# A change to a kernel

A Trainium2 kernel in raw Bass. Each change is traced through the code before it is run; then its result is given, and at the end why.

## The inputs

From the reference program:

~~~python
kernel_name = 'mk_gnn_resnorm_d4_gnn_r32_69cb88'
~~~

The reference program's inputs, by name, type and shape:

~~~text
x: float32 [3125, 128]
src: int32 [103125]
dst: int32 [103125]
edge_weight: float32 [103125]
L0_gnn_weight: float32 [128, 128]
L0_gnn_b: float32 [128]
L1_gnn_W: float32 [128, 128]
L1_gnn_att_src: float32 [4, 32]
L1_gnn_att_dst: float32 [4, 32]
L1_gnn_gat_bias: float32 [128]
L1_gnn_skip_W: float32 [128, 128]
L1_gnn_skip_b: float32 [128]
L1_gnn_ln_g: float32 [128]
L1_gnn_ln_b: float32 [128]
L2_gnn_Wq: float32 [128, 128]
L2_gnn_Wk: float32 [128, 128]
L2_gnn_Wv: float32 [128, 128]
L2_gnn_Wo: float32 [128, 128]
L3_gnn_w1_l: float32 [128, 256]
L3_gnn_w1_r: float32 [128, 256]
L3_gnn_b1: float32 [256]
L3_gnn_w2_l: float32 [256, 128]
L3_gnn_w2_r: float32 [256, 128]
L3_gnn_b2: float32 [128]
~~~

## The kernel

This version passes the check below. Parts that the changes do not touch are left out, as marked.

~~~python
from contextlib import ExitStack
import concourse.bass as bass
from concourse import mybir
F32 = mybir.dt.float32
BF16 = mybir.dt.bfloat16
I32 = mybir.dt.int32
I16 = mybir.dt.int16
ALU = mybir.AluOpType
ACT = mybir.ActivationFunctionType
AX_X = mybir.AxisListType.X
P = 128
N = 3125
D = 128
E = 103125
NT = -(-N // P)
NP = NT * P
REST = N - (NT - 1) * P
BANK = 512
CW = 400
NCW = NP // CW
HALF = NP // 2
HB = NCW // 2
UN = 5
HEADS = 4
PAIR = 64
C = D // HEADS
# ... lines 27 to 36 left out
LAPS = 4 * (NP // (4 * WD * LW))
# ... lines 38 to 43 left out
UNROLL = 4
EARLY = 2
# ... lines 46 to 51 left out
FULL_NODES = (NT - 1) * (C + 1)
# ... lines 53 to 106 left out
def edge_tables(nc, k):
    with ExitStack() as ctx:
# ... lines 109 to 113 left out
        BW = BT * P
# ... lines 115 to 145 left out
        end = sb("end", [P, WT])
        crowd = sb("crowd", [P, WT])
        first = sb("first", [P, WT])
        more = sb("more", [P, WT])
        past = sb("past", [P, WT])
        before = sb("before", [P, WT])
        nought = sb("nought", [P, 2 * (NP - ROWS) * NP // P])
        ps = ctx.enter_context(nc.psum_tensor("ps_tab", [P, 8, BANK], F32))
# ... lines 154 to 169 left out
        def _(sp):
# ... lines 171 to 184 left out
            sp.dma_start(k.X[0:REST, NT - 1, :], k.x[(NT - 1) * P:N, :]).then_inc(x_in, 16)
# ... lines 186 to 242 left out
        def _(dve):
# ... lines 244 to 269 left out
            def place(b):
# ... lines 271 to 285 left out
            def unpack_near(b):
                cols = slice(b * BW, (b + 1) * BW)
# ... lines 288 to 308 left out
            dve.wait_ge(summed, 1)
# ... lines 310 to 313 left out
        def _(pe):
# ... lines 315 to 348 left out
            pe.matmul(ps[:, 1, 16:16 + WT - 1], wrap[:], start[:, 1:WT], start=False, stop=True,
                      skip_group_check=True).then_inc(shifted, 1)
# ... lines 351 to 356 left out
            for q in range(1, WT):
                last = pe.matmul(ps[:, 1, 32 + q:32 + WT], ones[:], more[:, 0:WT - q], start=False, stop=True,
                                 skip_group_check=True)
            last.then_inc(summed, 1)
# ... lines 361 to 364 left out
        def _(act):
# ... lines 366 to 373 left out
            act.activation(pair[:, :, :, 1], ew[:], ACT.Copy).then_inc(ew_ready, 1)
            for v, column in ((0, k.col_ids), (1, k.col_weight)):
                act.wait_ge(cols_turned, v + 1)
                act.activation(column[:, 0:4 * P], ps[:, 2 + 2 * v, :], ACT.Copy).then_inc(cols_taken, 1)
                act.activation(column[:, 4 * P:ECOL], ps[:, 3 + 2 * v, 0:ECOL - 4 * P], ACT.Copy).then_inc(cols_taken, 1)
# ... lines 379 to 382 left out
            for b in range(BATCHES):
                cols = slice(b * BW, (b + 1) * BW)
# ... lines 385 to 389 left out
                act.activation(weight[:, cols], ps[:, 7, 0:BW], ACT.Copy).then_inc(taken, 1)
                act.wait_ge(turned, 2 * b + 2)
                act.activation(ids[:, cols], ps[:, 6, 0:BW], ACT.Copy).then_inc(taken, 1)
            flat_out(2, k.before)
def build_matrices(nc, k):
    with ExitStack() as ctx:
# ... lines 396 to 406 left out
        ps = ctx.enter_context(nc.psum_tensor("bm_ps", [P, 8, BANK], F32))
# ... lines 408 to 420 left out
        PIECES = (LAPS // UNROLL - 1) // EARLY
# ... lines 422 to 430 left out
        def each_crowded(eng, work, prepare=None, conclude=None):
# ... lines 432 to 489 left out
        def _(pe):
            pe.sem_inc(used, RING)
            pe.sem_inc(copied, 4)
            def products(lap, u, nth):
                def place(i, plane):
# ... lines 495 to 521 left out
        def _(act):
# ... lines 523 to 527 left out
            def copy_out(lap, u, nth):
                act.wait_ge(used, lap + (RING + 1))
                for h in range(2):
                    bank = BANKS * u + HALF_BANKS * h
                    act.wait_ge(stored[u][h], nth * 16 + 16)
                    act.activation(stage[:, u, HALF_LW * h:HALF_LW * (h + 1)].rearrange("p (b w) v c -> p b (w v c)", b=HALF_BANKS),
                                   ps[0:KEYS, bank:bank + HALF_BANKS, 0:PER_BANK * WIDE], ACT.Copy).then_inc(copied, 1)
# ... lines 535 to 547 left out
            def reload_early():
                for t in range(EARLY):
                    act.wait_ge(k.early_in[t], PIECES * 16)
# ... lines 551 to 558 left out
        def _(sp):
# ... lines 560 to 565 left out
            def load_early(t, n):
                sp.dma_start(k.pair[:, t, bass.ds(n * PIECE, PIECE)].rearrange("p (t h l) -> p t h l", t=1, l=SL),
                             k.weight_rs[:, t:t + 1, bass.ds(n * (HI // PIECES), HI // PIECES)]).then_inc(k.early_in[t], 16)
            with sp.Fori(0, 1) as some:
                four_laps(store, some)
            for t in range(EARLY):
                with sp.Fori(1 + t * PIECES, 1 + (t + 1) * PIECES) as some:
                    four_laps(store, some)
                    load_early(t, some - (1 + t * PIECES))
# ... lines 575 to 577 left out
def tile_columns(t, width=D, per_bank=4):
    return t // per_bank, (t % per_bank) * width
def flat(ps, columns=NP):
# ... lines 581 to 583 left out
def hold(eng, sem, value, held):
    eng.wait_ge(sem, value)
    eng.sem_inc(held, 1)
class Chain:
    def __init__(self, eng, sem):
        self.eng, self.sem, self.n = eng, sem, 0
    def step(self, ins):
        self.n += 1
        ins.then_inc(self.sem, 1)
        self.eng.wait_ge(self.sem, self.n)
# ... lines 594 to 601 left out
def gcn_gat_rows(nc, k, heads, cols, e, count):
    with ExitStack() as ctx:
# ... lines 604 to 607 left out
        TWO = 2
        WIDE = TWO * P
        SUPERS = -(-NT // TWO)
        LAST = SUPERS - 1
        RINGS = 6
# ... lines 613 to 618 stand in the diff
        GROUPS = ((0, 12), (12, 20), (20, 25))
        PLACES = (((0, 0, 3), (1, 3, 3), (2, 6, 3), (3, 9, 3)), ((4, 12, 3), (5, 15, 3), (6, 18, 2)),
                  ((7, 20, 3), (3, 23, 2)))
        TURNED = ((0, 12), (12, 25))
# ... lines 623 to 639 left out
        att = e_flat[:, UN * D:(UN + 2) * D].rearrange("p (s h c) -> p s h c", s=2, c=C)
        mixed = e_flat[:, (UN + 2) * D:(UN + 4) * D].rearrange("p (s h c) -> p s h c", s=2, c=C)
# ... lines 642 to 654 left out
        node = sb("gr_node", [P, TWO, TWO * (C + 1)])
        ps = ctx.enter_context(nc.psum_tensor("gr_ps", [P, 8, BANK], F32))
# ... lines 657 to 664 left out
        (set_up, looped, masked, bests, small, ranged, turned, raised, weighed, summed, drained, joined, kept, turned_n,
# ... lines 666 to 670 left out
        node_stored = [sem(f"gr_node_stored{i}") for i in range(TWO)]
# ... lines 672 to 674 left out
        both = k.ident[0:ROWS, :].rearrange("p (q c) -> p q c", c=PAIR)[:, :, 0:C + 1]
        def need(eng, what, value):
            if not isinstance(value, int) or value > 0:
                eng.wait_ge(what, value)
        def is_super(g, which):
            return isinstance(g, int) and g == which
        def width(g):
            return 1 if is_super(g, LAST) else TWO
        def slot(g, h):
            return h % TWO if is_super(g, LAST) else 0
        def places(g, h):
            first = slot(g, h) * P
            return slice(first, first + (REST if is_super(g, LAST) else WIDE))
        def rows(g):
# ... lines 689 to 700 stand in the diff
            if h < TWO:
                return g, h + TWO
            return (None if is_super(g, LAST) else g + 1), h - TWO
        def counts_done(g):
            return g * 5 + (2 * width(g) + 1)
        @block.sync
        def _(sp):
            def load(g, j):
                load_rows(sp, count[:, j, :], k.count_rs, g * TWO + j).then_inc(loaded[j], 16)
            def store_node(g, h):
                n = TWO * (C + 1)
                hold(sp, kept, g * HEADS + (h + 1), held_sp)
                sp.dma_start(k.node_d[:, h, bass.ds(g * (TWO * (C + 1)), n)], node[:, h % TWO, 0:n]
                             ).then_inc(node_stored[h % TWO], 16)
            def super_tile(g):
                if not is_super(g, 0):
                    store_node(g - 1, HEADS - 1)
                if is_super(g, LAST):
                    for i in range(TWO):
                        sp.wait_ge(node_stored[i], LAST * TWO * 16)
                    sp.dma_start(count[:, 1, 0:HEADS * FULL_NODES].rearrange("p (h c) -> p h c", h=HEADS), k.node_d
                                 ).then_inc(nodes_in, 16)
                hold(sp, turned_n, counts_done(g), held_sp)
                hold(sp, masked, g * TWO + width(g), held_sp)
                if not is_super(g, LAST):
                    for j in range(width(g + 1)):
                        load(g + 1, j)
                hold(sp, taken_n, counts_done(g), held_sp)
                w = width(g) * P
                sp.dma_start(counts_out[:, :, bass.ds(g * WIDE, w)], count_t[:, :, 0:w]).then_inc(stored, 16)
                if not is_super(g, LAST):
                    for h in range(HEADS - 1):
                        store_node(g, h)
# ... lines 734 to 740 left out
            load(0, 0)
            load(0, 1)
            sp.dma_start(k.skip_w[:], k.L1_gnn_skip_W).then_inc(next_in, 16)
            for n, v in enumerate((k.L1_gnn_gat_bias, k.L1_gnn_skip_b, k.L1_gnn_ln_g, k.L1_gnn_ln_b)):
# ... lines 745 to 751 stand in the diff
        def _(pool):
            pool.memset(big[:], BIG).then_inc(set_up, 1)
# ... lines 754 to 759 stand in the diff
                    pool.wait_ge(gcn_used, t + (1 - UN))
                    pool.tensor_copy(left[:, u, :].unsqueeze(1), k.X[:, bass.ds(t, 1), :]).then_inc(gcn_left, 1)
            def super_tile(g):
                for j in range(width(g)):
                    pool.wait_ge(loaded[j], g * 16 + 16)
                    own = count[:, j, bass.ds((g * TWO + j) * P, P)]
                    pool.tensor_tensor(own, own, k.ident[:], ALU.add).then_inc(looped, 1)
            super_tile(0)
# ... lines 768 to 770 left out
            with pool.Fori(TWO, LAST - 1) as g:
                super_tile(g)
            super_tile(LAST - 1)
            super_tile(LAST)
        @block.tensor
        def _(pe):
            def gcn_sums():
                def add_tile(u, tile):
                    for b in range(NCW):
                        last = pe.matmul(ps[:, b, 0:CW], left[:, u, :], tile[:, b * CW:(b + 1) * CW],
                                         start=False, stop=True, skip_group_check=True)
# ... lines 782 to 811 left out
            def mix(n):
# ... lines 813 to 815 left out
                        pe.wait_ge(heads_out, 1)
                    for i in range(tiles):
                        last = pe.matmul(ps[:, b, i * WIDTH:(i + 1) * WIDTH], XT[:, (first + i) * P:(first + i + 1) * P],
                                         mixing[:], start=True, stop=True)
# ... lines 820 to 839 stand in the diff
                first, blocks = ((0, CUT), (CUT, CUT), (2 * CUT, 1))[part]
                for j in range(width(g)):
                    for s in range(blocks):
                        bank = 0 if part == 2 else 3 * j + s // 4
# ... lines 844 to 850 left out
            def first_counts(g):
                pe.wait_ge(looped, g * TWO + width(g))
                need(pe, raised, g * (HEADS * PIECES))
                turn_counts(g, 0)
            def other_counts(g):
                pe.wait_ge(raised, g * (HEADS * PIECES) + PIECES)
                turn_counts(g, 1)
            def last_counts(g):
                pe.wait_ge(taken_n, g * 5 + (width(g) + 1))
                turn_counts(g, 2)
            def gather(g, h, s):
                for j in range(width(g)):
                    c = (slot(g, h) + j) * P
                    last = pe.matmul(ps[j * PAIR:j * PAIR + C + 1, 7, 0:rows(g)], heads[:, h, s, :], e[:, s, c:c + rows(g)],
                                     start=s == 0, stop=s == NT - 1, skip_group_check=True)
                return last
            def gather_first(g, h):
                u = g * HEADS + h
                pe.wait_ge(weighed, u * 2 + 1)
                need(pe, drained, u)
                for s in range(CUT):
                    gather(g, h, s)
            def gather_chunk(g, h, i):
                if i == RINGS:
                    pe.wait_ge(weighed, (g * HEADS + h) * 2 + 2)
                for s in range(i * BLOCKS, min(NT, (i + 1) * BLOCKS)):
                    last = gather(g, h, s)
                if i == PIECES - 1:
                    last.then_inc(summed, 1)
            def join(g, h):
                u = g * HEADS + h
                pe.wait_ge(drained, u + 1)
                need(pe, kept, u)
                pe.matmul(ps[:, 6, 0:TWO * (C + 1)], out_t[0:ROWS, :], both, start=True, stop=True
                          ).then_inc(joined, 1)
            def super_tile(g):
                for h in range(HEADS):
                    g0, h0 = (g, h - 1) if h else (g - 1, HEADS - 1)
                    before = h > 0 or not is_super(g, 0)
                    for i in range(RINGS):
                        turn_piece(g, h, i)
                    for i in range(RINGS, PIECES):
# ... lines 893 to 899 stand in the diff
                    if before:
                        join(g0, h0)
# ... lines 902 to 907 stand in the diff
                else:
                    pe.wait_ge(rows_kept, rows_parts(h - 1) + n + 1)
                first, end = GROUPS[n]
                for t in range(first, end, PER_BANK):
# ... lines 912 to 924 left out
            def turn_rows(h, half):
                for t in range(*TURNED[half]):
                    b, c = tile_columns(t)
                    last = pe.transpose(ps[:, b, c:c + P], cols[:, h, t:t + 1].to_broadcast([P, P]), k.ident[:])
# ... lines 929 to 964 left out
            turn_rows(2, 1)
            pe.wait_ge(rows_kept, rows_parts(2) + 1)
            turn_rows(3, 0)
            pe.wait_ge(rows_kept, rows_parts(3))
# ... lines 969 to 980 stand in the diff
                act.wait_ge(looped, g * TWO + (j + 1))
                need(act, bests, g * (2 * HEADS) - (1 - j))
                act.activation(closed[:, j], count[:, j], ACT.Relu, scale=-BIG, bias=big[:]).then_inc(masked, 1)
            def power(g, h, i):
                act.wait_ge(turned, (g * HEADS + h) * PIECES + (i + 1))
# ... lines 986 to 992 stand in the diff
                    need(act, stored, g * 16)
                    need(act, weighed, g * (2 * HEADS) - 1)
                else:
                    need(act, weighed, g * (2 * HEADS))
                w = width(g)
                for j in range(w if part < 2 else 1):
                    act.wait_ge(turned_n, g * 5 + (part * w + j + 1))
                    if part < 2:
                        act.activation(count_t[:, part * CUT:(part + 1) * CUT, j * P:(j + 1) * P],
                                       ps[:, 3 * j:3 * j + 3, :].rearrange("p b (s c) -> p (b s) c", c=P), ACT.Copy
                                       ).then_inc(taken_n, 1)
                    else:
                        act.activation(count_t[:, 2 * CUT, 0:w * P], ps[:, 0, 0:w * P], ACT.Copy).then_inc(taken_n, 1)
            def drain(g, h):
# ... lines 1007 to 1020 stand in the diff
                    before = h > 0 or not is_super(g, 0)
                    for i in range(PIECES):
                        power(g, h, i)
                    if before:
                        drain(g0, h0)
# ... lines 1026 to 1038 stand in the diff
                act.activation(src_rows[:, h, cut], flat(ps)[:, cut], ACT.Copy).then_inc(rows_kept, 1)
            def take_early(j):
                act.wait_ge(turned_n, j + 1)
                for bank, banks, s in EARLY_BANKS[j]:
                    last = act.activation(count_t[:, s:s + banks * PER_BANK, j * P:(j + 1) * P],
                                          ps[:, bank:bank + banks, :].rearrange("p b (s c) -> p (b s) c", c=P), ACT.Copy)
                last.then_inc(taken_n, 1)
            def keep_turned(h, half):
                cut = slice(TURNED[half][0] * P, TURNED[half][1] * P)
                act.wait_ge(rows_made, rows_parts(h) + half + 1)
                act.activation(src_rows[:, h, cut], flat(ps)[:, cut], ACT.Copy, scale=4.0).then_inc(rows_kept, 1)
            def take_sums(piece):
                cut = slice(2 * piece * CW, 2 * (piece + 1) * CW)
                act.activation(agg[:, cut].rearrange("p (b c) -> p b c", c=CW), ps[:, 2 * piece:2 * piece + 2, 0:CW],
                               ACT.Copy).then_inc(sums_by_act, 1)
            def deviate(n):
                tiles = slice(*GROUPS[n])
                act.wait_ge(var_ready, n + 1)
                act.activation(norm.root[:, tiles], norm.var[:, tiles], ACT.Sqrt, scale=1.0 / D, bias=eps[:]
                               ).then_inc(root_ready, 1)
            def take_x(n):
                first, end = GROUPS[n]
                act.wait_ge(x_turned, n + 1)
                act.activation(XT[:, first * P:end * P], flat(ps)[:, first * P:end * P], ACT.Copy).then_inc(xt_out, 1)
            def take_heads(n):
                act.wait_ge(headed, n + 1)
                for b, first, tiles in PLACES[n]:
                    own = slice(first, first + tiles)
                    mixed = ps[:, b, 0:tiles * WIDTH].rearrange("p (s w) -> p s w", w=WIDTH)
                    act.activation(heads[:, :, own, 0:C].rearrange("p h s c -> p s h c"),
                                   mixed[:, :, 0:D].rearrange("p s (h c) -> p s h c", c=C), ACT.Copy)
                    last = act.activation(cols[:, :, own].rearrange("p k s -> p s k"), mixed[:, :, D:WIDTH], ACT.Copy)
                last.then_inc(heads_out, 1)
            act.dma_start(gcn_w[:], k.L0_gnn_weight).then_inc(weights_in, 16)
            act.dma_start(gcn_bias[:], k.L0_gnn_b.rearrange("(p a) -> p a", a=1)).then_inc(weights_in, 16)
            act.dma_start(mixing[:, 0:D], k.L1_gnn_W).then_inc(weights_in, 16)
# ... lines 1075 to 1081 stand in the diff
            act.activation(out_t[:, 0:1], eps[:], ACT.Sqrt)
            act.wait_ge(gcn_used, NT)
            take_sums(0)
            take_sums(2)
            for b in range(NCW):
                act.wait_ge(layered, b + 1)
                act.activation(HT[:, b * CW:(b + 1) * CW], ps[:, b, 0:CW], ACT.Relu, bias=gcn_bias[:]).then_inc(rectified, 1)
            mask(0, 0)
            deviate(0)
            take_early(0)
            mask(0, 1)
# ... lines 1093 to 1103 left out
            for n in range(len(GROUPS)):
                take_heads(n)
            for h in range(BY_PRODUCT, HEADS):
                for half in range(2):
                    keep_turned(h, half)
# ... lines 1109 to 1117 stand in the diff
                cut = slice(2 * piece * CW, 2 * (piece + 1) * CW)
                dve.tensor_copy(agg[:, cut].rearrange("p (b c) -> p b c", c=CW), ps[:, 2 * piece:2 * piece + 2, 0:CW]
                                ).then_inc(sums_by_dve, 1)
            def add_x(n):
                first, end = GROUPS[n]
                dve.wait_ge(turned_h, -(-end // PER_BANK))
                steps.step(dve.tensor_tensor(T[:, first:end], tiles_of(ps)[:, first:end], k.X[:, first:end], ALU.add))
            def measure(n):
                first, end = GROUPS[n]
                own = slice(first, end)
# ... lines 1128 to 1136 left out
            def scale(n):
                first, end = GROUPS[n]
                own = slice(first, end)
# ... lines 1140 to 1147 left out
            def best(g, h, j):
                if is_super(g, 0):
                    hold(dve, rows_kept, rows_parts(h + 1), held)
                hold(dve, masked, g * TWO + (j + 1), held)
                done = g * (2 * HEADS) + (width(g) * h + j)
                if not isinstance(done, int) or done:
                    hold(dve, bests, done, held)
                n = columns(g)
                dve.tensor_tensor_reduce(out=unread[:, 0:n], in0=src_rows[:, h, 0:n],
                                         in1=closed[:, j, 0:n], scale=1.0, scalar=FLOOR, op0=ALU.subtract, op1=ALU.max,
                                         accum_out=best_u[:, h % TWO, j:j + 1]).then_inc(bests, 1)
            def level(g, pair):
                w = width(g)
                hs = slice(TWO * pair, TWO * pair + TWO)
                at = bass.ds(g * TWO, w)
                minus_d = cols[:, HEADS + TWO * pair:HEADS + TWO * pair + TWO, at]
                shifts = cols[:, 2 * HEADS:4 * HEADS, at].rearrange("p (k h) s -> p k h s", k=2)[:, :, hs]
                bound = under[:, :, 0:w]
                done = (g * TWO + pair) * 2
# ... lines 1167 to 1170 left out
                dve.wait_ge(small, done + 1)
                dve.scalar_tensor_tensor(bound, bound, 0.2, bound, ALU.mult, ALU.min).then_inc(small, 1)
                dve.wait_ge(small, done + 2)
                dve.tensor_tensor(bounds_u[:, :, hs, 0:w], bound.unsqueeze(1).to_broadcast([P, 2, TWO, w]), shifts, ALU.add
                                  ).then_inc(levelled, 1)
            def slot_free(g, h):
                return 1 if is_super(g, LAST) and h else 0
            def span(g, h):
                u = g * HEADS + h
                need(dve, turned, (u - slot_free(g, h)) * PIECES)
                dve.wait_ge(levelled, g * TWO + (h // TWO + 1))
                n = columns(g)
                for j in range(width(g)):
                    last = dve.tensor_scalar(r[:, slot(g, h) + j, 0:n], src_rows[:, h, 0:n], bounds_u[:, 1, h, j:j + 1],
                                             bounds_u[:, 0, h, j:j + 1], ALU.add, ALU.max)
                last.then_inc(ranged, 1)
            def weigh(g, h, first, last):
                part = e[:, first:last, places(g, h)]
                dve.scalar_tensor_tensor(part, part, 1.0, count_t[:, first:last, places(g, 0)], ALU.min, ALU.mult
                                         ).then_inc(weighed, 1)
            def weigh_first(g, h):
                dve.wait_ge(raised, (g * HEADS + h) * PIECES + RINGS)
                if h == 0:
                    dve.wait_ge(taken_n, g * 5 + width(g))
                weigh(g, h, 0, CUT)
            def weigh_rest(g, h):
                dve.wait_ge(raised, (g * HEADS + h) * PIECES + PIECES)
                if h == 0:
                    dve.wait_ge(taken_n, counts_done(g))
                weigh(g, h, CUT, NT)
            def add_own(g):
                for j in range(TWO):
                    dve.wait_ge(loaded[j], g * 16 + 16)
                    own = count[:, j, (g * TWO + j) * P:(g * TWO + j + 1) * P]
                    dve.tensor_tensor(own, own, k.ident[:], ALU.add).then_inc(looped, 1)
            def first_super():
                for h in range(TWO):
                    for j in range(TWO):
                        best(0, h, j)
                level(0, 0)
                span(0, 0)
                best(0, 2, 0)
                best(0, 2, 1)
# ... lines 1214 to 1230 stand in the diff
                best(1, 1, 1)
                level(1, 0)
            def super_tile(g):
                for h in range(HEADS):
                    span(g, h)
                    if h:
                        weigh_rest(g, h - 1)
                    else:
                        weigh_rest(g - 1, HEADS - 1)
                    g2, h2 = next_best(g, h)
                    best(g2, h2, 0)
                    if not h % TWO:
                        weigh_first(g, h)
                    if width(g2) > 1:
                        best(g2, h2, 1)
                    if h % TWO:
                        weigh_first(g, h)
                        level(g2, h2 // TWO)
            steps = Chain(dve, normed)
            dve.wait_ge(weights_in, 5 * 16)
            for s in range(2):
                last = dve.tensor_tensor(mixed[:, s], mixing[:, 0:D].rearrange("p (h c) -> p h c", c=C), att[:, s], ALU.mult
# ... lines 1253 to 1274 left out
            with dve.Fori(1, LAST - 1) as g:
                super_tile(g)
            super_tile(LAST - 1)
            span(LAST, 0)
            weigh_rest(LAST - 1, HEADS - 1)
            best(LAST, 2, 0)
            span(LAST, 1)
# ... lines 1282 to 1301 stand in the diff
            return ctx.enter_context(nc.sbuf_tensor(name, shape, dt))
        def sem(name):
            return ctx.enter_context(nc.semaphore(name))
        RING = 4
        PIECES = ((4, 0, 4), (5, 4, 4), (6, 8, 4), (4, 12, 4), (5, 16, 4), (6, 20, 4), (4, 24, 1))
        NPIECE = len(PIECES)
        FREE_AT = (0, 0, 0, 1, 2, 3, 4)
        LAPS = NT // RING - 1
# ... lines 1310 to 1342 left out
        node = ring[3][:, 0:HEADS * FULL_NODES].rearrange("p (h t c) -> p h t c", h=HEADS, c=C + 1)
        ps = ctx.enter_context(nc.psum_tensor("ar_ps", [P, 8, BANK], F32))
        loaded = [sem(f"ar_loaded{u}") for u in range(RING)]
        (big_set, left_ready, masked, scored, bounds, bounded, raised, weighed, turned, taken, summed, kept,
# ... lines 1347 to 1359 left out
        def each_tile_of(eng, step, first=0):
# ... lines 1361 to 1368 left out
        def _(sp):
# ... lines 1370 to 1377 left out
            with sp.Fori(0, LAPS) as lap:
                for u in range(RING):
                    t = lap * RING + u
                    sp.wait_ge(weighed, t * 2 + (2 * RING + 2))
                    load(t + RING, u)
            for t in range(LAPS * RING, NT - RING):
                sp.wait_ge(weighed, t * 2 + (2 * RING + 2))
                load(t + RING, t % RING)
            load_sources(sp, k, ring[0], 0).then_inc(ring_in[0], 16)
            for u in range(1, UN):
                sp.wait_ge(weighed, (NT - UN + u) * 2 + (2 * RING + 2))
# ... lines 1389 to 1410 left out
        def _(pe):
# ... lines 1412 to 1442 left out
            def score(t, u, s):
                pe.wait_ge(left_ready, t + 1)
                pe.wait_ge(bounds, t * 2 + (s + 2))
                for b in range(HB):
                    cols = slice(s * HALF + b * CW, s * HALF + (b + 1) * CW)
                    last = pe.matmul(ps[:, b, 0:CW], left[:, u % RING, :], k.XT[:, cols], start=True, stop=True)
                last.then_inc(scored, 1)
            def turn_piece(t, u, i):
                bank, first, n = PIECES[i]
                halves = 1 if (first + n) * P <= HALF else 2
                pe.wait_ge(weighed, t * 2 + (2 * RING + halves))
                pe.wait_ge(taken, t * NPIECE + (NPIECE + FREE_AT[i]))
                for j in range(n):
                    last = pe.transpose(ps[:, bank, j * P:(j + 1) * P],
                                        p[:, u % 2, (first + j) * P:(first + j + 1) * P], k.ident[:])
                last.then_inc(turned, 1)
            def gather(t, i):
                bank, first, n = PIECES[i]
                pe.wait_ge(taken, t * NPIECE + (NPIECE + i + 1))
                if i == 0:
                    pe.wait_ge(kept, t + 1)
# ... lines 1464 to 1466 left out
                if i == NPIECE - 1:
                    last.then_inc(summed, 1)
# ... lines 1469 to 1510 left out
            pe.wait_ge(kept, NT + 1)
# ... lines 1512 to 1525 left out
        def _(act):
            act.sem_inc(taken, NPIECE)
            def mask(t, u, lap):
                act.wait_ge(loaded[u], lap * 16 + 16)
                if not isinstance(t, int) or t > 1:
                    act.wait_ge(bounds, t * 2 + 1)
                act.activation(closed[:, u % 2], counts[u], ACT.Relu, scale=-BIG, bias=big[:]).then_inc(masked, 1)
            def raise_halves(t, u):
                act.wait_ge(bounded, t + 1)
                for s in range(2):
                    half = p[:, u % 2, s * HALF:(s + 1) * HALF]
                    act.activation(half, half, ACT.Exp, scale=-1.0, bias=low[:, u % 2]).then_inc(raised, 1)
            def take(t, i):
                bank, first, n = PIECES[i]
                act.wait_ge(turned, t * NPIECE + (2 * NPIECE + i + 1))
                act.activation(pt[:, i, 0:n * P], ps[:, bank, 0:n * P], ACT.Copy).then_inc(taken, 1)
# ... lines 1542 to 1550 left out
            def take_turned(n, turned_by, out, before=0):
                first, end = (ENDS if before else GROUPS)[n]
                act.wait_ge(turned_by, before + n + 1)
                act.activation(k.XT[:, first * P:end * P], flat(ps)[:, first * P:end * P], ACT.Copy).then_inc(out, 1)
# ... lines 1555 to 1559 left out
            def normalise_tiles(layer, n, first, end, dst, ready):
                act.wait_ge(mean_ready, layer * len(GROUPS) + n + 1)
                for t in range(first, end):
                    last = act.activation(dst[:, t], T[:, t], ACT.Identity, scale=norm.root[:, t:t + 1],
                                          bias=norm.mean[:, t:t + 1])
                last.then_inc(ready, 1)
            def take_query(b):
                act.wait_ge(query_made, b + 1)
                act.activation(QN[:, b * CW:(b + 1) * CW], ps[:, CHUNK_BANK[b], 0:CW], ACT.Copy).then_inc(query_out, 1)
            def take_values(j):
                first, end = j * PER_BANK, min(NT, (j + 1) * PER_BANK)
                act.wait_ge(values_made, j + 1)
                act.activation(values[:, first:end].rearrange("p t d -> p (t d)"), ps[:, 4 + j % 4, 0:(end - first) * D],
                               ACT.Copy).then_inc(values_out, 1)
# ... lines 1574 to 1576 left out
            act.activation(turned_w[:].rearrange("p n d -> p (n d)"), ps[:, 7, 0:3 * D], ACT.Copy).then_inc(w_out, 1)
# ... lines 1578 to 1581 left out
            act.activation(joint[:, 1], ps[:, 7, D:2 * D], ACT.Copy, scale=0.5).then_inc(joint_out, 1)
# ... lines 1583 to 1603 left out
            act.activation(norm.root[:], norm.var[:], ACT.Sqrt, scale=1.0 / D, bias=eps[:, 1:2]).then_inc(root_ready, 1)
            act.wait_ge(mean_ready, 2 * NG + 1)
            for first, end in ((SHARE, ENDS[1][1]), ENDS[2]):
                for t in range(first, end):
                    last = act.activation(k.X[:, t], mixed[:, t], ACT.Identity, scale=norm.root[:, t:t + 1],
                                          bias=norm.mean[:, t:t + 1])
# ... lines 1610 to 1613 left out
        def _(dve):
            dve.sem_inc(bounds, 2)
            dve.sem_inc(weighed, 2 * RING)
            dve.sem_inc(kept, 1)
# ... lines 1618 to 1694 left out
            def weigh(t, u, s):
                dve.wait_ge(raised, t * 2 + (s + 1))
                half = slice(s * HALF, (s + 1) * HALF)
                dve.tensor_tensor_reduce(out=p[:, u % 2, half], in0=p[:, u % 2, half], in1=counts[u % RING][:, half],
                                         scale=1.0, scalar=0.0, op0=ALU.mult, op1=ALU.add,
                                         accum_out=z_u[:, u % 2, s:s + 1]).then_inc(weighed, 1)
            def keep(t, u):
                dve.wait_ge(weighed, t * 2 + (2 * RING + 2))
                dve.tensor_scalar(z[:, 0:1], z_u[:, u % 2, 0:1], z_u[:, u % 2, 1:2], 1e-30, ALU.add, ALU.max
                                  ).then_inc(mixed_step, 1)
                dve.wait_ge(mixed_step, t * 3 + 1)
                dve.reciprocal(z[:, 1:2], z[:, 0:1]).then_inc(mixed_step, 1)
                dve.wait_ge(mixed_step, t * 3 + 2)
                dve.wait_ge(summed, t + 1)
                own = mixed[:, bass.ds(t, 1), :]
                dve.scalar_tensor_tensor(own, ps[:, 7, 0:D].unsqueeze(1), z[:, 1:2], k.X[:, bass.ds(t, 1), :], ALU.mult,
                                         ALU.add).then_inc(kept, 1)
                dve.wait_ge(kept, t + 2)
                dve.bn_stats(norm.s6[:, bass.ds(t, 1), :].rearrange("p t c -> p (t c)"),
                             own.rearrange("p t d -> p (t d)")).then_inc(mixed_step, 1)
# ... lines 1715 to 1785 left out
def sage_rows(nc, k, ring, ring_in, left, parts, counts_head):
    with ExitStack() as ctx:
# ... lines 1788 to 1791 left out
        LAPS = NT // UN
# ... lines 1793 to 1814 left out
        ps = ctx.enter_context(nc.psum_tensor("sage_ps", [P, 8, BANK], F32))
# ... lines 1816 to 1827 left out
        def last_bank(t):
            return min(NCW - 1, ((t + 1) * P - 1) // CW)
        def wait_sums(eng, n, b):
            if b < NCW - 1:
                eng.wait_ge(bank_summed, n * (NCW - 1) + b + 1)
            else:
                eng.wait_ge(used, UN + (n + 1) * NT)
        @block.sync
        def _(sp):
# ... lines 1837 to 1847 left out
            for n in (0, 2, 1):
# ... lines 1849 to 1853 left out
                if full < end:
                    sp.dma_start(k.out[(NT - 1) * P:N, :], T[0:REST, NT - 1, :]).then_inc(stored, 16)
# ... lines 1856 to 1886 left out
        def _(pe):
            pe.sem_inc(used, UN)
            def sums(n, u, left_parts, right, opens=False, signals=False):
                for b in range(NCW):
                    if opens and n:
                        pe.wait_ge(own_out, b + 1)
                    for i, part in enumerate(left_parts):
                        last = pe.matmul(ps[:, b, 0:CW], part, right[:, columns(b)], start=opens and i == 0, stop=True,
                                         skip_group_check=True)
# ... lines 1896 to 1916 left out
            def layers():
# ... lines 1918 to 1927 left out
                for j in range(YB):
                    for t in range(j * PER_BANK, min(NT, (j + 1) * PER_BANK)):
                        pe.wait_ge(hid, NCW + last_bank(t) + 1)
# ... lines 1931 to 1940 left out
            def finish():
                for j in range(YB):
                    for t in range(j * PER_BANK, min(NT, (j + 1) * PER_BANK)):
                        pe.wait_ge(gated, last_bank(t) + 1)
                        c = t % PER_BANK * D
                        pe.matmul(ps[:, j, c:c + D], gate[:, t * P:(t + 1) * P], k.ident[:], start=True, stop=True)
                        last = pe.matmul(ps[:, j, c:c + D], k.ident[:], k.X[:, t, :], start=False, stop=True,
                                         skip_group_check=True)
# ... lines 1949 to 1960 left out
        def _(dve):
# ... lines 1962 to 2006 left out
            def add_own(b):
                dve.wait_ge(meant, b + 1)
                dve.tensor_tensor(gate[:, columns(b)], gate[:, columns(b)], own_t[:, columns(b)], ALU.add
                                  ).then_inc(z_ready, 1)
# ... lines 2011 to 2054 left out
        def _(act):
# ... lines 2056 to 2064 left out
            for h in range(2):
                for b in range(NCW):
                    act.wait_ge(made, h * NCW + b + 1)
                    act.activation(hidden[:, h, columns(b)], ps[:, b, 0:CW], ACT.Relu, bias=b1[:, h:h + 1]).then_inc(hid, 1)
            for b in range(NCW):
                act.wait_ge(own_made, b + 1)
                act.activation(own_t[:, columns(b)], ps[:, b, 0:CW], ACT.Identity, bias=b2[:]).then_inc(own_out, 1)
# ... lines 2072 to 2082 left out
            def write_rows(n, first, end):
                act.wait_ge(mean_ready, n + 1)
                for t in range(first, end):
                    last = act.activation(T[:, t], tiles_of(ps)[:, t], ACT.Identity, scale=norm.root[:, t:t + 1],
                                          bias=norm.mean[:, t:t + 1])
# ... lines 2088 to 2103 left out
def program(nc, ins, out):
# ... lines 2105 to 2117 left out
    with ExitStack() as ctx:
# ... lines 2119 to 2149 left out
        k.last_node = sb("last_node", [P, HEADS, C + 1])
        with (nc.sbuf_tensor("heads", [P, HEADS, NT, C + 1], F32) as heads,
              nc.sbuf_tensor("att_cols", [P, 4 * HEADS, NT], F32) as cols,
              nc.sbuf_tensor("exponentials", [P, NT, 2 * P], F32) as e):
# ... lines 2154 to 2183 left out
~~~

## The check

Each version is built for the chip and then run in the instruction-level simulator with its race detector on. The run must end, and the outputs must be finite and agree with the reference within bounds. A version can fail by a data race, a semaphore race, a deadlock, NaN or inf, wrong values, a read of memory that it has not written, or a refusal by the build. The simulator fills memory that was never written with NaN and refuses most reads of bytes that still belong to an earlier tile.

## Change 1, to the kernel above

~~~diff
--- before.py
+++ after.py
@@ -613,6 +613,7 @@
         BLOCKS = 2
         PIECES = -(-NT // BLOCKS)
         CUT = RINGS * BLOCKS
+        PER_PIECE = -(-NT // (PIECES - RINGS))
         ROWS = PAIR + C + 1
         FLOOR = -1.0e29
         WIDTH = D + 4 * HEADS
@@ -689,12 +690,17 @@
             return REST if is_super(g, LAST) else P
         def columns(g):
             return NP if is_super(g, LAST) else N
-        def each_super(eng, work):
+        def each_super(eng, work, last):
             work(0)
             with eng.Fori(1, LAST - 1) as g:
                 work(g)
             work(LAST - 1)
-            work(LAST)
+            last()
+        def ring_bank(g, h, i):
+            return (h * PIECES + i if is_super(g, LAST) else i) % RINGS
+        def last_sums(h):
+            first = h % TWO * PAIR
+            return slice(first, first + C + 1)
         def rows_parts(h):
             return 3 * min(h, BY_PRODUCT) + 2 * max(h - BY_PRODUCT, 0)
         def next_best(g, h):
@@ -745,7 +751,7 @@
                 sp.dma_start(k.vecs[:, n], v.partition_broadcast(P)).then_inc(next_in, 16)
             for n, v in enumerate((k.L2_gnn_Wq, k.L2_gnn_Wk, k.L2_gnn_Wv, k.L2_gnn_Wo)):
                 sp.dma_start(k.wjoin[:, n], v).then_inc(next_in, 16)
-            each_super(sp, super_tile)
+            each_super(sp, super_tile, lambda: super_tile(LAST))
             sp.wait_ge(stored, SUPERS * 16)
             sp.wait_ge(nodes_in, 16)
         @block.gpsimd
@@ -754,6 +760,7 @@
             pool.memset(eps[:], EPS_LN).then_inc(set_up, 1)
             pool.tensor_copy(left, k.X[:, 0:UN, :]).then_inc(gcn_left, 1)
             pool.memset(heads[:], 1.0).then_inc(set_up, 1)
+            pool.memset(k.last_node[:], 1.0).then_inc(set_up, 1)
             with pool.Fori(1, NT // UN) as lap:
                 for u in range(UN):
                     t = lap * UN + u
@@ -820,20 +827,22 @@
                 last.then_inc(headed, 1)
             def turn_piece(g, h, i):
                 u = g * HEADS + h
+                chained = is_super(g, LAST) and h > 0
                 if i == 0:
                     pe.wait_ge(ranged, u + 1)
-                    need(pe, raised, u * PIECES)
+                    if not chained:
+                        need(pe, raised, u * PIECES)
                     if h == 0:
                         pe.wait_ge(taken_n, g * 5 + width(g))
                     if h == 1:
                         pe.wait_ge(taken_n, counts_done(g))
-                if i >= RINGS:
+                if i >= RINGS or chained:
                     pe.wait_ge(raised, u * PIECES + (i - RINGS + 1))
                 n = rows(g)
                 for s in range(i * BLOCKS, min(NT, (i + 1) * BLOCKS)):
                     for j in range(width(g)):
                         c = s % BLOCKS * WIDE + j * P
-                        last = pe.transpose(ps[:, i % RINGS, c:c + n], r[0:n, slot(g, h) + j, s * P:(s + 1) * P],
+                        last = pe.transpose(ps[:, ring_bank(g, h, i), c:c + n], r[0:n, slot(g, h) + j, s * P:(s + 1) * P],
                                             k.ident[0:n, 0:n])
                 last.then_inc(turned, 1)
             def turn_counts(g, part):
@@ -893,7 +902,7 @@
                         if before:
                             gather_chunk(g0, h0, i)
                         turn_piece(g, h, i)
-                    if h == HEADS - 1 and not is_super(g, LAST):
+                    if h == HEADS - 1:
                         first_counts(g + 1)
                     if h == 0:
                         other_counts(g)
@@ -902,6 +911,40 @@
                     if h == 0:
                         last_counts(g)
                     gather_first(g, h)
+            def gather_last(h, first, end):
+                u = LAST * HEADS + h
+                if first == 0:
+                    pe.wait_ge(weighed, u * 2 + 1)
+                    if h == 0:
+                        pe.wait_ge(drained, u)
+                    if h >= TWO:
+                        pe.wait_ge(kept, u + 1 - TWO)
+                if first <= CUT < end:
+                    pe.wait_ge(weighed, u * 2 + 2)
+                for s in range(first, end):
+                    last = pe.matmul(ps[0:REST, 7, last_sums(h)], e[:, s, places(LAST, h)], heads[:, h, s, :],
+                                     start=s == 0, stop=s == NT - 1, skip_group_check=True)
+                if end == NT:
+                    last.then_inc(summed, 1)
+            def last_super():
+                g = LAST
+                for i in range(RINGS):
+                    turn_piece(g, 0, i)
+                for i in range(RINGS, PIECES):
+                    gather_chunk(g - 1, HEADS - 1, i)
+                    turn_piece(g, 0, i)
+                other_counts(g)
+                join(g - 1, HEADS - 1)
+                last_counts(g)
+                for h in range(1, HEADS):
+                    for i in range(RINGS):
+                        turn_piece(g, h, i)
+                    for i in range(RINGS, PIECES):
+                        done = (i - RINGS) * PER_PIECE
+                        gather_last(h - 1, done, min(NT, done + PER_PIECE))
+                        turn_piece(g, h, i)
+                gather_last(HEADS - 1, 0, CUT)
+                gather_last(HEADS - 1, CUT, NT)
             def source_rows(h, n):
                 if h == 0:
                     pe.wait_ge(xt_out, n + 1)
@@ -969,12 +1012,9 @@
             turn_rows(3, 1)
             pe.wait_ge(rows_kept, rows_parts(HEADS))
             pe.matmul(ps[:, 7, 0:P], k.zeros[:, 0:P], k.zeros[:, 0:P], start=True, stop=True).then_inc(opened, 1)
-            pe.wait_ge(set_up, 3)
+            pe.wait_ge(set_up, 4)
             pe.wait_ge(padded, 1)
-            each_super(pe, super_tile)
-            for i in range(RINGS, PIECES):
-                gather_chunk(LAST, HEADS - 1, i)
-            join(LAST, HEADS - 1)
+            each_super(pe, super_tile, last_super)
         @block.scalar
         def _(act):
             def mask(g, j):
@@ -986,7 +1026,7 @@
                 w = width(g) * rows(g)
                 for s in range(i * BLOCKS, min(NT, (i + 1) * BLOCKS)):
                     c = s % BLOCKS * WIDE
-                    last = act.activation(e[:, s, places(g, h)], ps[:, i % RINGS, c:c + w], ACT.Exp, bias=cols[:, h, s:s + 1])
+                    last = act.activation(e[:, s, places(g, h)], ps[:, ring_bank(g, h, i), c:c + w], ACT.Exp, bias=cols[:, h, s:s + 1])
                 last.then_inc(raised, 1)
             def take_counts(g, part):
                 if part == 0:
@@ -1007,14 +1047,12 @@
                 act.wait_ge(summed, g * HEADS + (h + 1))
                 act.activation(out_t[:], ps[:, 7, 0:P], ACT.Copy).then_inc(drained, 1)
             def keep(g, h):
-                w = width(g)
                 act.wait_ge(joined, g * HEADS + (h + 1))
-                if is_super(g, LAST):
-                    place = k.last_node[:, h, :]
-                else:
-                    need(act, node_stored[h % TWO], (g * TWO + h // TWO) * 16)
-                    place = node[:, h % TWO, :]
-                act.activation(place, ps[:, 6, 0:w * (C + 1)], ACT.Copy).then_inc(kept, 1)
+                need(act, node_stored[h % TWO], (g * TWO + h // TWO) * 16)
+                act.activation(node[:, h % TWO, :], ps[:, 6, 0:TWO * (C + 1)], ACT.Copy).then_inc(kept, 1)
+            def keep_last(h):
+                act.wait_ge(summed, LAST * HEADS + (h + 1))
+                act.activation(k.last_node[0:REST, h, :], ps[0:REST, 7, last_sums(h)], ACT.Copy).then_inc(kept, 1)
             def super_tile(g):
                 for h in range(HEADS):
                     g0, h0 = (g, h - 1) if h else (g - 1, HEADS - 1)
@@ -1026,13 +1064,31 @@
                     if h == 0:
                         take_counts(g, 1)
                         take_counts(g, 2)
-                    if h == (2 if is_super(g, 0) else 1) and not is_super(g, LAST):
+                    if is_super(g, 0):
+                        if h == 1:
+                            mask(1, 0)
+                        if h == 2:
+                            mask(1, 1)
+                    elif h == 1:
                         for j in range(width(g + 1)):
                             mask(g + 1, j)
-                    if h == HEADS - 1 and not is_super(g, LAST):
+                    if h == HEADS - 1:
                         take_counts(g + 1, 0)
                     if before:
                         keep(g0, h0)
+            def last_super():
+                g = LAST
+                for i in range(PIECES):
+                    power(g, 0, i)
+                drain(g - 1, HEADS - 1)
+                take_counts(g, 1)
+                take_counts(g, 2)
+                keep(g - 1, HEADS - 1)
+                for h in range(1, HEADS):
+                    for i in range(PIECES):
+                        power(g, h, i)
+                    keep_last(h - 1)
+                keep_last(HEADS - 1)
             def keep_rows(h, n):
                 cut = slice(GROUPS[n][0] * P, GROUPS[n][1] * P)
                 act.wait_ge(rows_made, rows_parts(h) + n + 1)
@@ -1075,7 +1131,7 @@
             for s, a in ((0, k.L1_gnn_att_src), (1, k.L1_gnn_att_dst)):
                 act.dma_start(att[:, s].rearrange("p h c -> p (h c)"), a.rearrange("h c -> (h c)").partition_broadcast(P)
                              ).then_inc(weights_in, 16)
-            act.wait_ge(set_up, 3)
+            act.wait_ge(set_up, 4)
             act.wait_ge(watt_step, 3)
             act.activation(wide_watt[:], watt[:, 0:HEADS].unsqueeze(2).to_broadcast([P, HEADS, P]), ACT.Copy, scale=0.8
                            ).then_inc(spread, 1)
@@ -1109,9 +1165,7 @@
             act.activation(out_t[:, 0:1], eps[:], ACT.Exp)
             act.wait_ge(opened, 1)
             act.wait_ge(heads_out, len(GROUPS))
-            each_super(act, super_tile)
-            drain(LAST, HEADS - 1)
-            keep(LAST, HEADS - 1)
+            each_super(act, super_tile, last_super)
         @block.vector
         def _(dve):
             def take_sums(piece):
@@ -1214,17 +1268,17 @@
                 best(0, 3, 0)
                 weigh_first(0, 0)
                 span(0, 1)
+                weigh_rest(0, 0)
                 best(0, 3, 1)
                 level(0, 1)
-                weigh_rest(0, 0)
                 weigh_first(0, 1)
+                add_own(1)
                 span(0, 2)
                 weigh_rest(0, 1)
-                add_own(1)
+                best(1, 0, 0)
                 weigh_first(0, 2)
                 span(0, 3)
                 weigh_rest(0, 2)
-                best(1, 0, 0)
                 best(1, 0, 1)
                 weigh_first(0, 3)
                 best(1, 1, 0)
@@ -1282,20 +1336,20 @@
             weigh_first(LAST, 0)
             best(LAST, 3, 0)
             level(LAST, 1)
+            span(LAST, 2)
             weigh_rest(LAST, 0)
-            span(LAST, 2)
             weigh_first(LAST, 1)
             weigh_rest(LAST, 1)
             span(LAST, 3)
-            for h in range(2, HEADS):
-                weigh_first(LAST, h)
-                weigh_rest(LAST, h)
             dve.wait_ge(next_in, 9 * 16)
             dve.tensor_tensor(k.vecs[:, 0], k.vecs[:, 0], k.vecs[:, 1], ALU.add)
             dve.wait_ge(turned_n, counts_done(LAST))
             dve.wait_ge(masked, LAST * TWO + 1)
             dve.tensor_tensor(count[:, 0].rearrange("p (t d) -> p t d", d=D), k.X[:],
                               k.vecs[:, 3].unsqueeze(1).to_broadcast([P, NT, D]), ALU.add)
+            for h in range(2, HEADS):
+                weigh_first(LAST, h)
+                weigh_rest(LAST, h)
 def attend_rows(nc, k, deg, ring, ring_in, left_head, parts_head, counts_head):
     with ExitStack() as ctx:
         def sb(name, shape, dt=F32):
~~~

### Trace

1. Hunks in order.
- PER_PIECE = ceil(25/(13-6)) = 4.
- `each_super` takes a `last` callable. New `ring_bank` and `last_sums` appear.
- SP passes a lambda for the last super-tile.
- Pool memsets `k.last_node` and increments `set_up`, so waits for 3 become 4.
- PE `turn_piece` gains `chained` and ring banks that run across heads.
- New PE `gather_last` and `last_super` use bank 7 in two column halves. The drain and join of the last super-tile go.
- ACT `power` uses `ring_bank`. `keep` shrinks. New `keep_last` reads bank 7 into `last_node`. The masks of super-tile 1 are split over h=1 and h=2.
- DVE reorders `first_super` and the tail.

2. Ring banks. LAST=12, so chained head h piece i has lap number 13h+i and bank (13h+i)%6. Does each piece wait for its previous occupant? Head 1 piece 0 uses bank 1, whose last occupant is head 0 piece 7. The wait `raised >= u*PIECES + (i - RINGS + 1)` is u1*13-5, which means 8 pieces of head 0, and that includes piece 7. Head 2 piece 5 (lap 31, bank 1) waits for lap 25, the last of head 1. `power` uses the same formula. The counts also use banks 0 to 2, and `h == 1` waits `taken_n >= counts_done(g)`. This closes.

3. Slots of `e`. Does `power(LAST,2,0)` overwrite what `gather_last(0)` reads? It waits `turned` of head 2, and PE issues all of `gather_last(0)` during head 1. The Trainium skill, TensorE page, states that MATMULs complete in program order, so the gathers are finished. Head 3 against `gather_last(1)` is the same case. Head 1 uses slot 1, and the chunks of (LAST-1,3) all precede `turn_piece(1,0)`. Safe.

4. Gather arithmetic. `done` runs 0,4,8,12,16,20,24 and the last range is 24..25. The wait for the second weighing sits at `first <= CUT < end`, which is 12..16. The tail calls (0,12) and (12,25) wait for it once, in the second. Operands: lhsT `e` [128,53], rhs `heads` [128,33], output [53,33]. These are legal and in one bank. Each `start=True` opens only after the preceding group has been fully issued, so the clearing of bits in bank 7 harms no open sum.

5. `last_node`. Rows 53..127 come from the Pool memset and rows 0..52 from `keep_last`. ACT waits `set_up` 4 first, so the memset precedes the copies.

6. Deadlock in the tail. DVE: span(LAST,2) needs turned u1*13, which is head 0 complete. weigh_rest(LAST,0) needs raised of head 0 and counts, which ACT takes right after head 0. weigh_first(LAST,1) needs six pieces of head 1, which PE issues before `gather_last(0)`. weigh_rest(LAST,1) needs all of head 1, and PE passes its gathers with weigh_rest(LAST,0) already done. span(LAST,3) needs turned u2*13. The large add waits `turned_n` and `masked`, both reached early. Heads 2 and 3 follow. No cycle.

7. Deadlock in `first_super`. The bests in order give best(0,3,0) number 7, and mask(1,0) needs bests 8-1=7 and looped 3. add_own(1) comes after weigh_first(0,1). Its loads need masked 2 and turned_n 5, which do not depend on mask(1,0). best(1,0,0) needs masked 3, which ACT gives after power(0,1) and drain(0,0); the drain needs weigh_rest(0,0), issued earlier. mask(1,1) needs bests 8 and looped 4, both earlier than best(1,0,1). No cycle, and the counts stay in order.

8. Hand-over before the last head. `gather_last(0)` waits `drained >= u`, so the drain of (LAST-1,3) has left bank 7. PE calls join(LAST-1,3) before last_counts; ACT's drain needs only the sums issued in the loop. first_counts(LAST) is issued at h=3 of LAST-1. These close.

9. Bank 7 between heads. Is the ACT read of one head ordered with the PE write of the next? The read is `ps[0:REST, 7, last_sums(h)]` in `keep_last(h)`. The write is `ps[0:REST, 7, last_sums(h)]` in `gather_last`. Head 0 has columns 0..33 and head 1 has 64..97, in the same bank 7 and the same quadrants 0 and 1. The only kept wait is `if h >= TWO: pe.wait_ge(kept, u + 1 - TWO)`. For h=1 there is none. For h=2 it is LAST*4+1, which covers keep_last(0) but not keep_last(1).

10. Can another semaphore order them? PE reaches `gather_last(1,0,4)` after turn_piece(LAST,2,5), whose wait is raised u2*13, the increment of power(1,12). ACT issues keep_last(0) directly after power(1,12). Its own wait, summed 49, was met before turn_piece(1,12). The weighed wait leads to weigh_first(LAST,1), which needs six pieces raised. DVE in the tail waits for no `kept`. So nothing orders keep_last(0) before gather_last(1). In time they also sit together: power(1,12) releases the copy on ACT and, after two short transposes, the gather on PE. Heads 1 and 2 repeat it.

11. Does the disjointness of the columns close it? The Trainium skill, PSUM page, says a TensorE write against a ScalarE read in one bank and 32-partition quadrant collides even at disjoint columns, and must be guarded by bank and quadrant. The two uses share partitions 0..52. The removed `need(pe, drained, u)` was what separated successive heads here. This stays open.

12. Weighing. The rings, slots, counts and tail order close. The one fault is the unordered access to bank 7 by PE and ACT, present on every schedule as a missing order. The values would be right if the access were judged by bytes alone, which leaves room for a pass. The forecast is a PSUM bank conflict between keep_last(h) and gather_last(h+1).

Verdict before the run: it fails with a data race (chance of passing: 36 in 100).

### Result

The version failed with a data race.

~~~text
PsumBankConflict: PSUM bank conflict (core 0): PE WRITE(gr_ps) and the earlier Activation READ(gr_ps) both use PSUM bank 7, partitions 0-31, and nothing orders them: the earlier instruction is Activation instruction #1774 and engine PE is only synchronized with Activation instructions through #1773.
Prior Instruction I-5390 : ACT Activation wait:S[gr_summed]>=49 out=[dt.float32@last_node_set:[[132, 53], [1, 33]]] in=[dt.float32@gr_ps_set+3584:[[4096, 53], [1, 33]], 0, 1, 0] func=ActivationFunctionType.Copy  update:S[gr_kept]++1
Current Instruction I-4327 :  PE Matmult wait:S[gr_weighed]>=99 out=[dt.float32@gr_ps_set+3648:[[4096, 53], [1, 33]]] in=[dt.float32@heads_set+825:[[3300, 128], [1, 33]], dt.float32@exponentials_set+128:[[6400, 128], [1, 53]]] start_tensor_calc=True stop_tensor_calc=False tile_size=(128, 64) tile_position=(0, 0) 
~~~

## Trying a fix

Steps 9 to 11 found it: `gr_summed>=49`, offset 3584 is `keep_last(0)`; `gr_weighed>=99`, offset 3648 is `gather_last(1, ...)`, both bank 7. Alternating banks 7 and 6 preserves overlap; head 1 must wait `kept` 48, since `keep(LAST - 1, 3)` reads bank 6.

~~~diff
--- before.py
+++ after.py
@@ -918,10 +918,10 @@
                     if h == 0:
                         pe.wait_ge(drained, u)
-                    if h >= TWO:
-                        pe.wait_ge(kept, u + 1 - TWO)
+                if h > 0:
+                    pe.wait_ge(kept, u + 1 - TWO)
                 if first <= CUT < end:
                     pe.wait_ge(weighed, u * 2 + 2)
                 for s in range(first, end):
-                    last = pe.matmul(ps[0:REST, 7, last_sums(h)], e[:, s, places(LAST, h)], heads[:, h, s, :],
+                    last = pe.matmul(ps[0:REST, 7 - h % TWO, last_sums(h)], e[:, s, places(LAST, h)], heads[:, h, s, :],
                                      start=s == 0, stop=s == NT - 1, skip_group_check=True)
                 if end == NT:
@@ -1053,5 +1053,5 @@
             def keep_last(h):
                 act.wait_ge(summed, LAST * HEADS + (h + 1))
-                act.activation(k.last_node[0:REST, h, :], ps[0:REST, 7, last_sums(h)], ACT.Copy).then_inc(kept, 1)
+                act.activation(k.last_node[0:REST, h, :], ps[0:REST, 7 - h % TWO, last_sums(h)], ACT.Copy).then_inc(kept, 1)
             def super_tile(g):
                 for h in range(HEADS):
~~~

Neighbouring heads now use different banks. Heads 2 and 3 wait for `kept` 49 and 50, the copies two heads earlier from their own bank; head 1 waits for 48, given before ACT starts that head. Rings and counts stay in banks 0 to 5, so bank 6 is free after the join. No wait closes a cycle. The remaining risk is a second fault in the reordered vector work or a left-out line. Chance of passing: 85 in 100.

The patched version passed the check.

The pass shows that, with neighbouring heads in banks 7 and 6, the simulator finds no unordered use of one bank by the matmuls and the copies; the patched version was not run on a chip. The try's "head 1 must wait `kept` 48" is too strong: before `gather_last(1, ...)`, `turn_piece(LAST, 2, 5)` waits on `raised` for `power(LAST, 1, 12)`, which ACT issues after `keep(LAST - 1, 3)`, so that read of bank 6 is already ordered. The bank split is what removes the fault. The patch cures the fault and gives up only the use of a single bank. Each copy may still overlap the next head's gathers. The column offsets of `last_sums` remain, though the bank split makes them needless.

## Why change 1 failed

The deciding rule is the PSUM page of the Trainium skill: a TensorE write and a ScalarE read in one bank and quadrant collide even at disjoint columns. Before the change, the last super-tile also went through `gather_first`, whose `need(pe, drained, u)` kept successive heads apart. By that page, overlap on a chip raises `PSUM_COLLISION` and mostly gives wrong read data; that was not run.

The trace in hindsight. The forecast was right. Steps 9 to 11 decided it.

Step 11's "The removed `need(pe, drained, u)`" is loosely worded: the line still stands in `gather_first`; only the last super-tile stopped calling it.

Step 10's "Heads 1 and 2 repeat it" agrees with the code: `gather_last(2)` waits `kept >= 49`, which leaves `keep_last(1)` unordered, and `gather_last(3)` waits `kept >= 50`, which leaves `keep_last(2)` unordered, so three pairs are open; the message reports only the first. In the patched version the two sides of each pair use different banks.

Recounted and correct: 8 pieces in step 2, lap 31 on bank 1, bests 7 and 8 in step 7, and the `raised` wait of step 10, 50*13 = 650. The patched version keeps the rings, the weighing order and the tail of these steps, so the doubts in steps 2 to 8 are settled for the simulator only.

To carry over. When a change packs successive accumulation groups into disjoint columns of one PSUM bank, check that a wait orders each evacuation by ScalarE before the next TensorE write to the same bank and quadrant, whatever the columns.
